# A change to a kernel

A Trainium2 kernel in raw Bass. Each change is traced through the code before it is run; then its result is given, and at the end why.

## The inputs

From the reference program:

~~~python
kernel_name = 'mk_cond_resid_d2_seqx_r4_ab7e6a'
_drawn_inputs = setup_inputs
def setup_inputs(seed: int=0):
    np.random.seed(seed)
    _w = jnp.asarray
    def _rec_inputs():
        import jax
        import jax.numpy as jnp
        _rk = jax.random.key(seed)
        x = -0.000125 + 0.9999 * jax.random.normal(jax.random.fold_in(_rk, 1), (8, 256, 256), jnp.float32)
        _lenS = 256 - jax.random.randint(jax.random.fold_in(_rk, 7), (8,), 0, max(1, 256 // 4) + 1, jnp.int32)
        _lenS2 = 256 - jax.random.randint(jax.random.fold_in(_rk, 8), (8,), 0, max(1, 256 // 4) + 1, jnp.int32)
        cond_1024 = -0.00493535 + 1.00056 * jax.random.normal(jax.random.fold_in(_rk, 11), (8, 256), jnp.float32)
        return (x, cond_1024)
    x, cond_1024 = _rec_inputs()
    def _L0_cond_setup():
        import jax, jax.numpy as jnp
        import numpy as np
        N, T, D, H = (64, 128, 256, 256)
        key = jax.random.key(seed)
        k1, k2, k3, k4 = jax.random.split(key, 4)
        x = jax.random.normal(k1, (N, T, D), dtype=jnp.float32)
        h0 = jax.random.normal(k2, (N, H), dtype=jnp.float32)
        Wx = jax.random.normal(k3, (D, H), dtype=jnp.float32) / np.sqrt(D)
        Wh = jax.random.normal(k4, (H, H), dtype=jnp.float32) / np.sqrt(H)
        b = jnp.zeros((H,), dtype=jnp.float32)
        return {'x': x, 'h0': h0, 'Wx': Wx, 'Wh': Wh, 'b': b}
    _L0_cond_all = _L0_cond_setup()
    _L0_cond_in = {k: v for k, v in _L0_cond_all.items() if k in ('Wx', 'Wh', 'b')}
    del _L0_cond_all
    def _L1_cond_setup():
        import jax, jax.numpy as jnp
        import numpy as np
        import math
        D = 256
        H = 256
        key = jax.random.key(seed)
        k1, k2, k3, k4 = jax.random.split(key, 4)
        x = jax.random.normal(k1, (64, 128, D), dtype=jnp.float32)
        h0 = jax.random.normal(k2, (64, H), dtype=jnp.float32)
        Wx = jax.random.normal(k3, (D, 4 * H), dtype=jnp.float32) / math.sqrt(D)
        Wh = jax.random.normal(k4, (H, 4 * H), dtype=jnp.float32) / math.sqrt(H)
        b = jnp.zeros((4 * H,), dtype=jnp.float32)
        return {'x': x, 'h0': h0, 'Wx': Wx, 'Wh': Wh, 'b': b}
    _L1_cond_all = _L1_cond_setup()
    _L1_cond_in = {k: v for k, v in _L1_cond_all.items() if k in ('Wx', 'Wh', 'b')}
    del _L1_cond_all
    return {'x': x, 'cond_1024': cond_1024, 'L0_cond_Wx': _L0_cond_in['Wx'], 'L0_cond_Wh': _L0_cond_in['Wh'], 'L0_cond_b': _L0_cond_in['b'], 'L1_cond_Wx': _L1_cond_in['Wx'], 'L1_cond_Wh': _L1_cond_in['Wh'], 'L1_cond_b': _L1_cond_in['b']}
def setup_inputs(seed=0):
    import zlib
    import numpy as np
    out = dict(_drawn_inputs(seed))
    spreads = {'L0_cond_b': (0.0, 0.1), 'L1_cond_b': (0.0, 0.285)}
    factors = {}
    for name, (base, spread) in spreads.items():
        noise = np.random.default_rng([zlib.crc32(name.encode()), seed]).standard_normal(out[name].shape)
        drawn = base * np.exp(spread * noise) if base else spread * noise
        out[name] = jnp.asarray(drawn.astype(out[name].dtype))
    for name, factor in factors.items():
        out[name] = (out[name] * factor).astype(out[name].dtype)
    return out
~~~

## The kernel

This version passes the check below.

~~~python
import concourse.bass as bass
from concourse import mybir
from contextlib import ExitStack
BATCH, T, D = 8, 256, 256
GATES = 4
TILES, LANES = 4, 32
HALVES = D // (TILES * LANES)
F = HALVES * LANES
PHASES = LANES // BATCH
GROUPS = T // PHASES
MAIN = 3 * F
SPARE = 32
WIDE = SPARE + F
SPLITS = 3
RING = 2
STEPS = RING * PHASES
LEAD = 2
LOOP_GROUPS = GROUPS - 2 * RING
def two_layer_program(nc, x, cond, rnn_wx_d, rnn_wh_d, rnn_b_d, lstm_wx_d, lstm_wh_d, lstm_b_d, out):
    fp32, bf16 = mybir.dt.float32, mybir.dt.bfloat16
    ALU = mybir.AluOpType
    TANH = mybir.ActivationFunctionType.Tanh
    COPY = mybir.ActivationFunctionType.Copy
    ctx = ExitStack()
    with ctx:
        def sbuf(name, shape, dtype=fp32):
            return ctx.enter_context(nc.sbuf_tensor(name, shape, dtype))
        def psum(name):
            return ctx.enter_context(nc.psum_tensor(name, [128, 512], fp32))
        def sem(name):
            return ctx.enter_context(nc.semaphore(name))
        rnn_wx = sbuf("rnn_wx", [128, HALVES, SPARE + TILES * F])
        rnn_wh = sbuf("rnn_wh", [128, HALVES, SPARE + TILES * F])
        lstm_wx = sbuf("lstm_wx", [128, HALVES, TILES, GATES * F])
        lstm_wh = sbuf("lstm_wh", [128, HALVES, TILES, GATES * F])
        rnn_b = sbuf("rnn_b", [128, HALVES])
        lstm_b = sbuf("lstm_b", [LANES * SPLITS, TILES * GATES * F])
        part = sbuf("part", [LANES * SPLITS, TILES * GATES * F], bf16)
        lstm_b_parts = sbuf("lstm_b_parts", [128, TILES, GATES * F], bf16)
        ones = sbuf("ones", [128, LANES], bf16)
        x_down = sbuf("x_down", [128, GROUPS, HALVES, LANES])
        cond_down = sbuf("cond_down", [128, HALVES, BATCH])
        x_in = sbuf("x_in", [128, RING, HALVES, LANES])
        x1_in = sbuf("x1_in", [128, RING, HALVES, LANES])
        rnn_h = sbuf("rnn_h", [128, STEPS, HALVES, LANES])
        lstm_h = sbuf("lstm_h", [128, PHASES, HALVES, LANES])
        rnn_z = sbuf("rnn_z", [128, HALVES, LANES])
        o_z = sbuf("o_z", [128, HALVES, LANES])
        gates = sbuf("gates", [128, 4 * HALVES, BATCH])
        tanh_o = sbuf("tanh_o", [128, HALVES, BATCH])
        terms = sbuf("terms", [128, 2 * HALVES, BATCH])
        y_down = sbuf("y_down", [128, RING, HALVES, LANES])
        rnn_acc = [psum(f"rnn_acc{r}") for r in range(RING)]
        lstm_acc = [psum(f"lstm_acc{r}") for r in range(RING)]
        o_acc = [psum(f"o_acc{r}") for r in range(RING)]
        lstm_z = psum("lstm_z")[:, 0:3 * HALVES * LANES].rearrange("q (k c) -> q k c", c=LANES)
        states = psum("states")[:, 0:2 * HALVES * BATCH].rearrange("q (k b) -> q k b", b=BATCH)
        new_c, tanh_c = states[:, 0:HALVES], states[:, HALVES:]
        x_loaded = sem("x_loaded")
        x_rest_loaded = sem("x_rest_loaded")
        cond_loaded = sem("cond_loaded")
        rnn_wx_loaded = sem("rnn_wx_loaded")
        rnn_wh_loaded = sem("rnn_wh_loaded")
        lstm_wx_loaded = sem("lstm_wx_loaded")
        lstm_wh_loaded = sem("lstm_wh_loaded")
        rnn_b_loaded = sem("rnn_b_loaded")
        lstm_b_loaded = sem("lstm_b_loaded")
        slot_free = [sem(f"slot_free{r}") for r in range(RING)]
        rnn_w_zeroed = sem("rnn_w_zeroed")
        b_zeroed = sem("b_zeroed")
        parts_zeroed = sem("parts_zeroed")
        b_step = sem("b_step")
        lstm_b_ready = sem("lstm_b_ready")
        ones_ready = sem("ones_ready")
        rnn_h_zeroed = sem("rnn_h_zeroed")
        lstm_h_zeroed = sem("lstm_h_zeroed")
        lstm_wx_scaled = sem("lstm_wx_scaled")
        lstm_wh_scaled = sem("lstm_wh_scaled")
        rnn_z_ready = sem("rnn_z_ready")
        rnn_z_turned = sem("rnn_z_turned")
        rnn_h_ready = sem("rnn_h_ready")
        x1_ready = sem("x1_ready")
        lstm_z_ready = sem("lstm_z_ready")
        lstm_z_turned = sem("lstm_z_turned")
        o_z_ready = sem("o_z_ready")
        o_z_turned = sem("o_z_turned")
        gates_ready = sem("gates_ready")
        terms_ready = sem("terms_ready")
        c_ready = sem("c_ready")
        tanh_c_ready = sem("tanh_c_ready")
        lstm_h_ready = sem("lstm_h_ready")
        y_ready = sem("y_ready")
        x_in_ready = sem("x_in_ready")
        FIRST_X = LEAD + 1
        def cols(p):
            return slice(BATCH * (p % PHASES), BATCH * (p % PHASES + 1))
        block = ctx.enter_context(nc.Block())
        @block.sync
        def _(sp):
            sp.dma_start(x_down[:, 0:FIRST_X], x[:, 0:FIRST_X]).then_inc(x_loaded, 16)
            sp.dma_start(rnn_wx[:, :, SPARE:], rnn_wx_d).then_inc(rnn_wx_loaded, 16)
            sp.dma_start(rnn_wh[:, :, SPARE:], rnn_wh_d).then_inc(rnn_wh_loaded, 16)
            sp.dma_start(lstm_wx[:], lstm_wx_d).then_inc(lstm_wx_loaded, 16)
            sp.dma_start(lstm_wh[:], lstm_wh_d).then_inc(lstm_wh_loaded, 16)
            sp.dma_start(x_down[:, FIRST_X:GROUPS], x[:, FIRST_X:GROUPS]).then_inc(x_rest_loaded, 16)
            def store(g, r):
                sp.wait_ge(y_ready, g * PHASES + PHASES)
                sp.dma_start(out[:, bass.ds(g, 1)], y_down[:, r:r + 1]).then_inc(slot_free[r], 16)
            with sp.Fori(0, GROUPS // RING) as n:
                for r in range(RING):
                    store(n * RING + r, r)
            for r in range(RING):
                sp.wait_ge(slot_free[r], 16 + 16 * GROUPS // RING)
        @block.gpsimd
        def _(pool):
            nc.gpsimd.memset(lstm_b_parts[:], 0.0).then_inc(parts_zeroed, 1)
            def add_x1(x_group, r, p):
                nc.gpsimd.tensor_tensor(x1_in[:, r, :, cols(p)], x_group[:, :, cols(p)],
                                        rnn_h[:, (PHASES * r + p + 1) % STEPS, :, cols(p + 1)],
                                        ALU.add).then_inc(x1_ready, 1)
            def copy_x(g, r):
                nc.gpsimd.tensor_copy(x_in[:, r], x_down[:, bass.ds(g, 1)].rearrange("q o k c -> q (o k) c")) \
                    .then_inc(x_in_ready, 1)
            def period(g, r, rnn=True, next_x=True):
                for p in range(PHASES):
                    if rnn:
                        if p == 0:
                            pool.wait_ge(x_in_ready, g + 1)
                            pool.wait_ge(x1_ready, (g + LEAD) * PHASES)
                        pool.wait_ge(rnn_h_ready, (g + LEAD) * PHASES + p + 2)
                        pool.wait_ge(y_ready, g * PHASES + p + 1)
                        add_x1(x_in[:, r], r, p)
                    if next_x and p == 0:
                        copy_x(g + LEAD + 1, (r + LEAD + 1) % RING)
            pool.wait_ge(x_loaded, 16)
            for g in range(LEAD):
                for p in range(PHASES):
                    pool.wait_ge(rnn_h_ready, g * PHASES + p + 2)
                    add_x1(x_down[:, g], g, p)
            copy_x(LEAD, 0)
            pool.wait_ge(x_rest_loaded, 16)
            with pool.Fori(0, LOOP_GROUPS // RING) as n:
                for r in range(RING):
                    period(n * RING + r, r)
            for g in range(LOOP_GROUPS, GROUPS - LEAD):
                period(g, g % RING, next_x=g + LEAD + 1 < GROUPS)
        @block.scalar
        def _(act):
            act.dma_start(cond_down[:], cond).then_inc(cond_loaded, 16)
            act.dma_start(rnn_b[:], rnn_b_d).then_inc(rnn_b_loaded, 16)
            act.wait_ge(b_zeroed, 1)
            for n in range(SPLITS):
                act.dma_start(lstm_b[LANES * n:LANES * n + 1], lstm_b_d).then_inc(lstm_b_loaded, 16)
            act.wait_ge(cond_loaded, 16)
            act.wait_ge(rnn_h_zeroed, 1)
            nc.scalar.activation(rnn_h[:, 0, :, cols(0)], cond_down[:], COPY).then_inc(rnn_h_ready, 1)
            def rnn_tanh(s, r, p):
                slot = (PHASES * r + p + 1) % STEPS
                act.wait_ge(rnn_z_turned, s + 1)
                for k in range(HALVES):
                    last = nc.scalar.activation(rnn_h[:, slot, k, cols(p + 1)], rnn_z[:, k, cols(p)], TANH,
                                                bias=rnn_b[:, k:k + 1])
                last.then_inc(rnn_h_ready, 1)
            def period(g, r, rnn=True):
                for p in range(PHASES):
                    t = g * PHASES + p
                    act.wait_ge(lstm_z_turned, t + 1)
                    nc.scalar.activation(gates[:, 0:3 * HALVES], lstm_z[:, :, cols(p)], TANH).then_inc(gates_ready, 1)
                    act.wait_ge(o_z_turned, t + 1)
                    nc.scalar.activation(tanh_o[:], o_z[:, :, cols(p)], TANH)
                    act.wait_ge(c_ready, t + 2)
                    nc.scalar.activation(tanh_c, new_c, TANH, scale=0.5).then_inc(tanh_c_ready, 1)
                    if rnn:
                        rnn_tanh((g + LEAD) * PHASES + p, r, p)
            act.wait_ge(rnn_b_loaded, 16)
            for s in range(STEPS):
                rnn_tanh(s, s // PHASES, s % PHASES)
            with act.Fori(0, LOOP_GROUPS // RING) as n:
                for r in range(RING):
                    period(n * RING + r, r)
            for g in range(LOOP_GROUPS, GROUPS):
                period(g, g % RING, rnn=g + LEAD < GROUPS)
        @block.vector
        def _(dve):
            nc.vector.memset(rnn_h[:], 0.0).then_inc(rnn_h_zeroed, 1)
            nc.vector.memset(lstm_b[:], 0.0).then_inc(b_zeroed, 1)
            nc.vector.memset(ones[:], 0.0).then_inc(ones_ready, 1)
            dve.wait_ge(ones_ready, 1)
            for n in range(SPLITS):
                nc.vector.memset(ones[LANES * n:LANES * n + 1], 1.0).then_inc(ones_ready, 1)
            nc.vector.memset(rnn_wx[:, :, 0:SPARE], 0.0).then_inc(rnn_w_zeroed, 1)
            nc.vector.memset(rnn_wh[:, :, 0:SPARE], 0.0).then_inc(rnn_w_zeroed, 1)
            nc.vector.memset(lstm_h[:], 0.0).then_inc(lstm_h_zeroed, 1)
            nc.vector.memset(gates[:, 3 * HALVES:], 0.0).then_inc(c_ready, 1)
            for r in range(RING):
                nc.vector.memset(y_down[:, r], 0.0).then_inc(slot_free[r], 16)
            dve.wait_ge(cond_loaded, 16)
            dve.wait_ge(lstm_h_zeroed, 1)
            nc.vector.tensor_scalar(lstm_h[:, 0, :, cols(0)], cond_down[:], 2.0, None, ALU.mult).then_inc(lstm_h_ready, 1)
            def rnn_turn(s, r):
                dve.wait_ge(rnn_z_ready, s + 1)
                nc.vector.transpose(rnn_z[:].rearrange("q k c -> q (k c)"), rnn_acc[r][:, SPARE:WIDE]).then_inc(rnn_z_turned, 1)
            def scale(w, sigmoid, tanh, signal):
                for columns, factor in ((slice(0, 2 * F), sigmoid), (slice(2 * F, MAIN), tanh),
                                        (slice(MAIN, GATES * F), sigmoid)):
                    if factor != 1.0:
                        nc.vector.tensor_scalar(w[:, :, columns], w[:, :, columns], factor, None, ALU.mult) \
                            .then_inc(signal, 1)
            def period(n, g, r, rnn=True):
                for p in range(PHASES):
                    t = g * PHASES + p
                    dve.wait_ge(lstm_z_ready, t + 1)
                    nc.vector.transpose(lstm_z.rearrange("q k c -> q (k c)"), lstm_acc[r][:, 0:MAIN]) \
                        .then_inc(lstm_z_turned, 1)
                    dve.wait_ge(o_z_ready, t + 1)
                    nc.vector.transpose(o_z[:].rearrange("q k c -> q (k c)"), o_acc[r][:, SPARE:WIDE]) \
                        .then_inc(o_z_turned, 1)
                    dve.wait_ge(gates_ready, t + 1)
                    nc.vector.scalar_tensor_tensor(out=terms[:], in0=gates[:, 0:2 * HALVES], scalar=1.0,
                                                   in1=gates[:, 2 * HALVES:4 * HALVES],
                                                   op0=ALU.add, op1=ALU.mult).then_inc(terms_ready, 1)
                    dve.wait_ge(terms_ready, t + 1)
                    def update_c(out):
                        return nc.vector.scalar_tensor_tensor(out=out, in0=terms[:, HALVES:], scalar=0.5,
                                                              in1=terms[:, 0:HALVES], op0=ALU.mult, op1=ALU.add)
                    update_c(new_c).then_inc(c_ready, 1)
                    update_c(gates[:, 3 * HALVES:])
                    dve.wait_ge(tanh_c_ready, t + 1)
                    h = lstm_h[:, (p + 1) % PHASES, :, cols(p + 1)]
                    nc.vector.scalar_tensor_tensor(out=h, in0=tanh_o[:], scalar=1.0,
                                                   in1=tanh_c, op0=ALU.add, op1=ALU.mult).then_inc(lstm_h_ready, 1)
                    if p == 0:
                        dve.wait_ge(slot_free[r], n * 16 + 16)
                    dve.wait_ge(x1_ready, t + 1)
                    dve.wait_ge(lstm_h_ready, t + 2)
                    nc.vector.scalar_tensor_tensor(out=y_down[:, r, :, cols(p)], in0=h, scalar=0.5,
                                                   in1=x1_in[:, r, :, cols(p)],
                                                   op0=ALU.mult, op1=ALU.add).then_inc(y_ready, 1)
                    if rnn:
                        rnn_turn((g + LEAD) * PHASES + p, r)
            chain = [0]
            def link(instruction):
                instruction.then_inc(b_step, 1)
                chain[0] += 1
                dve.wait_ge(b_step, chain[0])
            def split(n, b, parts, signal):
                row = slice(LANES * n, LANES * n + 1)
                if n + 1 < SPLITS:
                    link(nc.vector.tensor_copy(part[:, 0:b.shape[-1]], b))
                    nc.vector.tensor_copy(parts[row], part[row, 0:b.shape[-1]]).then_inc(signal, 1)
                    link(nc.vector.tensor_tensor(b, b, part[:, 0:b.shape[-1]], ALU.subtract))
                else:
                    nc.vector.tensor_copy(parts[row], b[row]).then_inc(signal, 1)
            b_gates = lstm_b[:].rearrange("q (j n) -> q j n", j=TILES)
            b_parts = lstm_b_parts[:].rearrange("q j n -> q (j n)")
            for s in range(STEPS):
                rnn_turn(s, s // PHASES)
                if s == 0:
                    dve.wait_ge(lstm_b_loaded, 16 * SPLITS)
                    link(nc.vector.tensor_scalar(b_gates[:, :, 0:2 * F], b_gates[:, :, 0:2 * F], 0.5, None, ALU.mult))
                    link(nc.vector.tensor_scalar(b_gates[:, :, MAIN:], b_gates[:, :, MAIN:], 0.5, None, ALU.mult))
                    dve.wait_ge(parts_zeroed, 1)
                if 1 <= s < 1 + SPLITS:
                    split(s - 1, lstm_b[:], b_parts, lstm_b_ready)
                if s == 4:
                    dve.wait_ge(lstm_wx_loaded, 16)
                    for k in range(HALVES):
                        scale(lstm_wx[:, k], 0.5, 1.0, lstm_wx_scaled)
                if s == 5:
                    dve.wait_ge(lstm_wh_loaded, 16)
                    for k in range(HALVES):
                        scale(lstm_wh[:, k], 0.25, 0.5, lstm_wh_scaled)
            with dve.Fori(0, LOOP_GROUPS // RING) as n:
                for r in range(RING):
                    period(n, n * RING + r, r)
            for g in range(LOOP_GROUPS, GROUPS):
                period(g // RING, g, g % RING, rnn=g + LEAD < GROUPS)
        @block.tensor
        def _(pe):
            def add_product(acc, stationary, columns, start=False):
                m = stationary.shape[-1]
                for j in range(TILES):
                    moving = columns(j)
                    last = nc.tensor.matmul(acc[LANES * j:LANES * j + m, 0:moving.shape[-1]], stationary, moving,
                                            start=start, stop=True, skip_group_check=True,
                                            tile_position=(0, LANES * j))
                return last
            def rnn_columns(w):
                return lambda j: w[:, F * j:F * j + WIDE]
            def main_columns(w):
                return lambda j: w[:, j, 0:MAIN]
            def o_columns(w):
                return lambda j: w[:, j, MAIN - SPARE:MAIN + F]
            def rnn_input(r, stationary):
                for k in range(HALVES):
                    add_product(rnn_acc[r], stationary[:, k], rnn_columns(rnn_wx[:, k]), start=k == 0)
            def lstm_input(r, k, acc, columns):
                add_product(acc[r], x1_in[:, r, k], columns(lstm_wx[:, k]), start=k == 0)
            def lstm_bias(r, acc, columns):
                add_product(acc[r], ones[:], columns(lstm_b_parts[:]))
            def rnn_step(s, r, p):
                slot, m = PHASES * r + p, BATCH * (p + 1)
                pe.wait_ge(rnn_h_ready, s + 1)
                for k in range(HALVES):
                    last = add_product(rnn_acc[r], rnn_h[:, slot, k, 0:m], rnn_columns(rnn_wh[:, k]))
                last.then_inc(rnn_z_ready, 1)
            def lstm_step(t, r, p):
                m = BATCH * (p + 1)
                pe.wait_ge(lstm_h_ready, t + 1)
                for acc, columns, signal in ((lstm_acc, main_columns, lstm_z_ready), (o_acc, o_columns, o_z_ready)):
                    for k in range(HALVES):
                        last = add_product(acc[r], lstm_h[:, p, k, 0:m], columns(lstm_wh[:, k]))
                    last.then_inc(signal, 1)
            def prepare_lstm(part, r):
                if part < HALVES:
                    lstm_input(r, part, lstm_acc, main_columns)
                elif part == HALVES:
                    for k in range(HALVES):
                        lstm_input(r, k, o_acc, o_columns)
                if part == 1:
                    lstm_bias(r, lstm_acc, main_columns)
                if part == 2:
                    lstm_bias(r, o_acc, o_columns)
            def period(g, r, rnn=True, next_rnn=True, next_lstm=True):
                nxt = (r + 1) % RING
                for p in range(PHASES):
                    lstm_step(g * PHASES + p, r, p)
                    if rnn:
                        rnn_step((g + LEAD) * PHASES + p, r, p)
                    if next_lstm:
                        if p == 0:
                            pe.wait_ge(x1_ready, (g + 2) * PHASES)
                        prepare_lstm(p, nxt)
                    if next_rnn and p == PHASES - 1:
                        pe.wait_ge(x_in_ready, g + 2)
                        rnn_input(nxt, x_in[:, nxt])
            pe.wait_ge(x_loaded, 16)
            pe.wait_ge(rnn_w_zeroed, 2)
            pe.wait_ge(rnn_wx_loaded, 16)
            rnn_input(0, x_down[:, 0])
            rnn_input(1, x_down[:, 1])
            pe.wait_ge(rnn_wh_loaded, 16)
            for s in range(STEPS):
                rnn_step(s, s // PHASES, s % PHASES)
                if s == PHASES:
                    rnn_input(0, x_down[:, LEAD])
                    pe.wait_ge(lstm_wx_scaled, 2 * HALVES)
                    pe.wait_ge(x1_ready, PHASES)
                if s == PHASES + 1:
                    pe.wait_ge(lstm_b_ready, SPLITS)
                    pe.wait_ge(ones_ready, 1 + SPLITS)
                if s >= PHASES:
                    prepare_lstm(s - PHASES, 0)
            pe.wait_ge(lstm_wh_scaled, 3 * HALVES)
            with pe.Fori(0, LOOP_GROUPS // RING) as n:
                for r in range(RING):
                    period(n * RING + r, r)
            for g in range(LOOP_GROUPS, GROUPS):
                period(g, g % RING, rnn=g + LEAD < GROUPS, next_rnn=g + LEAD + 1 < GROUPS,
                       next_lstm=g + 1 < GROUPS)
def kernel(x, cond_1024, L0_cond_Wx, L0_cond_Wh, L0_cond_b, L1_cond_Wx, L1_cond_Wh, L1_cond_b):
    import numpy as np
    import concourse.bacc as bacc
    from concourse.bass_utils import run_bass_kernel_spmd
    def down(a):
        return a.reshape(TILES, HALVES, LANES, *a.shape[1:]).swapaxes(1, 2).reshape(TILES * LANES, HALVES, *a.shape[1:])
    def by_tile(w):
        w = w.reshape(*w.shape[:-1], -1, TILES, F)
        w = w[..., [0, 1, 3, 2], :, :] if w.shape[-3] == GATES else w
        w = np.moveaxis(w, -2, -3)
        return w.reshape(*w.shape[:-3], TILES, -1)
    def weights(w):
        return by_tile(down(np.asarray(w)))
    xt = np.asarray(x).reshape(BATCH, GROUPS, PHASES, D).transpose(3, 1, 2, 0).reshape(D, GROUPS, LANES)
    arrays = {
        "x": down(xt).transpose(0, 2, 1, 3),
        "cond": down(np.asarray(cond_1024).T),
        "rnn_wx": down(np.asarray(L0_cond_Wx)), "rnn_wh": down(np.asarray(L0_cond_Wh)),
        "rnn_b": down(np.asarray(L0_cond_b)),
        "lstm_wx": weights(L1_cond_Wx), "lstm_wh": weights(L1_cond_Wh),
        "lstm_b": by_tile(np.asarray(L1_cond_b)[None]).reshape(1, -1),
    }
    arrays = {f"{name}_dram": np.ascontiguousarray(a) for name, a in arrays.items()}
    nc = bacc.Bacc("TRN2", target_bir_lowering=False, num_devices=1)
    args = [nc.dram_tensor(name, a.shape, mybir.dt.from_np(a.dtype), kind="ExternalInput").ap()
            for name, a in arrays.items()]
    out = nc.dram_tensor("y_dram", (TILES * LANES, GROUPS, HALVES, LANES), mybir.dt.float32, kind="ExternalOutput").ap()
    two_layer_program(nc, *args, out)
    got = run_bass_kernel_spmd(nc, [arrays], core_ids=[0]).results[0]["y_dram"]
    got = got.reshape(TILES, LANES, GROUPS, HALVES, PHASES, BATCH).transpose(5, 2, 4, 0, 3, 1)
    return np.ascontiguousarray(got.reshape(BATCH, T, D))
~~~

## The check

Each version is built for the chip and then run in the instruction-level simulator with its race detector on. The run must end, and the outputs must be finite and agree with the reference within bounds. A version can fail by a data race, a semaphore race, a deadlock, NaN or inf, wrong values, a read of memory that it has not written, or a refusal by the build. The simulator fills memory that was never written with NaN and refuses most reads of bytes that still belong to an earlier tile.

## Change 1, to the kernel above

~~~diff
--- before.py
+++ after.py
@@ -14,7 +14,7 @@
 SPLITS = 3
 RING = 2
 STEPS = RING * PHASES
-LEAD = 2
+LEAD = 6
 LOOP_GROUPS = GROUPS - 2 * RING
 def two_layer_program(nc, x, cond, rnn_wx_d, rnn_wh_d, rnn_b_d, lstm_wx_d, lstm_wh_d, lstm_b_d, out):
     fp32, bf16 = mybir.dt.float32, mybir.dt.bfloat16
@@ -34,8 +34,8 @@
         lstm_wx = sbuf("lstm_wx", [128, HALVES, TILES, GATES * F])
         lstm_wh = sbuf("lstm_wh", [128, HALVES, TILES, GATES * F])
         rnn_b = sbuf("rnn_b", [128, HALVES])
-        lstm_b = sbuf("lstm_b", [LANES * SPLITS, TILES * GATES * F])
-        part = sbuf("part", [LANES * SPLITS, TILES * GATES * F], bf16)
+        lstm_b = sbuf("lstm_b", [TILES, GATES * F])
+        b_split = sbuf("b_split", [TILES, SPLITS, GATES * F], bf16)
         lstm_b_parts = sbuf("lstm_b_parts", [128, TILES, GATES * F], bf16)
         ones = sbuf("ones", [128, LANES], bf16)
         x_down = sbuf("x_down", [128, GROUPS, HALVES, LANES])
@@ -67,7 +67,6 @@
         lstm_b_loaded = sem("lstm_b_loaded")
         slot_free = [sem(f"slot_free{r}") for r in range(RING)]
         rnn_w_zeroed = sem("rnn_w_zeroed")
-        b_zeroed = sem("b_zeroed")
         parts_zeroed = sem("parts_zeroed")
         b_step = sem("b_step")
         lstm_b_ready = sem("lstm_b_ready")
@@ -91,9 +90,11 @@
         lstm_h_ready = sem("lstm_h_ready")
         y_ready = sem("y_ready")
         x_in_ready = sem("x_in_ready")
-        FIRST_X = LEAD + 1
+        FIRST_X = 3
         def cols(p):
             return slice(BATCH * (p % PHASES), BATCH * (p % PHASES + 1))
+        def place(s):
+            return s // PHASES % RING, s % PHASES
         block = ctx.enter_context(nc.Block())
         @block.sync
         def _(sp):
@@ -114,54 +115,54 @@
         @block.gpsimd
         def _(pool):
             nc.gpsimd.memset(lstm_b_parts[:], 0.0).then_inc(parts_zeroed, 1)
-            def add_x1(x_group, r, p):
+            pool.wait_ge(parts_zeroed, 1)
+            pool.wait_ge(b_step, 1 + 2 * SPLITS)
+            for n in range(SPLITS):
+                pool.dma_start(lstm_b_parts[LANES * n:LANES * n + 1], b_split[:, n]).then_inc(lstm_b_ready, 16)
+            def add_x1(x_group, s):
+                r, p = place(s)
                 nc.gpsimd.tensor_tensor(x1_in[:, r, :, cols(p)], x_group[:, :, cols(p)],
-                                        rnn_h[:, (PHASES * r + p + 1) % STEPS, :, cols(p + 1)],
-                                        ALU.add).then_inc(x1_ready, 1)
+                                        rnn_h[:, (s + 1) % STEPS, :, cols(p + 1)], ALU.add).then_inc(x1_ready, 1)
             def copy_x(g, r):
                 nc.gpsimd.tensor_copy(x_in[:, r], x_down[:, bass.ds(g, 1)].rearrange("q o k c -> q (o k) c")) \
                     .then_inc(x_in_ready, 1)
-            def period(g, r, rnn=True, next_x=True):
-                for p in range(PHASES):
-                    if rnn:
-                        if p == 0:
-                            pool.wait_ge(x_in_ready, g + 1)
-                            pool.wait_ge(x1_ready, (g + LEAD) * PHASES)
-                        pool.wait_ge(rnn_h_ready, (g + LEAD) * PHASES + p + 2)
-                        pool.wait_ge(y_ready, g * PHASES + p + 1)
-                        add_x1(x_in[:, r], r, p)
-                    if next_x and p == 0:
-                        copy_x(g + LEAD + 1, (r + LEAD + 1) % RING)
+            def period(g, r, steps=PHASES, next_x=True):
+                for p in range(steps):
+                    if p == 2:
+                        pool.wait_ge(x_in_ready, g + 2)
+                        pool.wait_ge(x1_ready, (g + 2) * PHASES)
+                    pool.wait_ge(rnn_h_ready, g * PHASES + p + LEAD + 2)
+                    add_x1(x_in[:, place(PHASES * r + p + LEAD)[0]], PHASES * r + p + LEAD)
+                    if next_x and p == 2:
+                        copy_x(g + 3, (r + 1) % RING)
             pool.wait_ge(x_loaded, 16)
-            for g in range(LEAD):
-                for p in range(PHASES):
-                    pool.wait_ge(rnn_h_ready, g * PHASES + p + 2)
-                    add_x1(x_down[:, g], g, p)
-            copy_x(LEAD, 0)
+            for s in range(LEAD):
+                pool.wait_ge(rnn_h_ready, s + 2)
+                add_x1(x_down[:, s // PHASES], s)
+            copy_x(1, 1)
+            copy_x(2, 0)
             pool.wait_ge(x_rest_loaded, 16)
             with pool.Fori(0, LOOP_GROUPS // RING) as n:
                 for r in range(RING):
                     period(n * RING + r, r)
-            for g in range(LOOP_GROUPS, GROUPS - LEAD):
-                period(g, g % RING, next_x=g + LEAD + 1 < GROUPS)
+            for g in range(LOOP_GROUPS, GROUPS - 1):
+                period(g, g % RING, steps=min(PHASES, T - LEAD - g * PHASES), next_x=g + 3 < GROUPS)
         @block.scalar
         def _(act):
             act.dma_start(cond_down[:], cond).then_inc(cond_loaded, 16)
             act.dma_start(rnn_b[:], rnn_b_d).then_inc(rnn_b_loaded, 16)
-            act.wait_ge(b_zeroed, 1)
-            for n in range(SPLITS):
-                act.dma_start(lstm_b[LANES * n:LANES * n + 1], lstm_b_d).then_inc(lstm_b_loaded, 16)
+            act.dma_start(lstm_b[:], lstm_b_d).then_inc(lstm_b_loaded, 16)
             act.wait_ge(cond_loaded, 16)
             act.wait_ge(rnn_h_zeroed, 1)
             nc.scalar.activation(rnn_h[:, 0, :, cols(0)], cond_down[:], COPY).then_inc(rnn_h_ready, 1)
-            def rnn_tanh(s, r, p):
-                slot = (PHASES * r + p + 1) % STEPS
-                act.wait_ge(rnn_z_turned, s + 1)
+            def rnn_tanh(done, s):
+                p = s % PHASES
+                act.wait_ge(rnn_z_turned, done)
                 for k in range(HALVES):
-                    last = nc.scalar.activation(rnn_h[:, slot, k, cols(p + 1)], rnn_z[:, k, cols(p)], TANH,
+                    last = nc.scalar.activation(rnn_h[:, (s + 1) % STEPS, k, cols(p + 1)], rnn_z[:, k, cols(p)], TANH,
                                                 bias=rnn_b[:, k:k + 1])
                 last.then_inc(rnn_h_ready, 1)
-            def period(g, r, rnn=True):
+            def period(g, r, rnn_steps=PHASES):
                 for p in range(PHASES):
                     t = g * PHASES + p
                     act.wait_ge(lstm_z_turned, t + 1)
@@ -170,20 +171,19 @@
                     nc.scalar.activation(tanh_o[:], o_z[:, :, cols(p)], TANH)
                     act.wait_ge(c_ready, t + 2)
                     nc.scalar.activation(tanh_c, new_c, TANH, scale=0.5).then_inc(tanh_c_ready, 1)
-                    if rnn:
-                        rnn_tanh((g + LEAD) * PHASES + p, r, p)
+                    if p < rnn_steps:
+                        rnn_tanh(t + LEAD + 1, PHASES * r + p + LEAD)
             act.wait_ge(rnn_b_loaded, 16)
-            for s in range(STEPS):
-                rnn_tanh(s, s // PHASES, s % PHASES)
+            for s in range(LEAD):
+                rnn_tanh(s + 1, s)
             with act.Fori(0, LOOP_GROUPS // RING) as n:
                 for r in range(RING):
                     period(n * RING + r, r)
             for g in range(LOOP_GROUPS, GROUPS):
-                period(g, g % RING, rnn=g + LEAD < GROUPS)
+                period(g, g % RING, rnn_steps=T - LEAD - g * PHASES)
         @block.vector
         def _(dve):
             nc.vector.memset(rnn_h[:], 0.0).then_inc(rnn_h_zeroed, 1)
-            nc.vector.memset(lstm_b[:], 0.0).then_inc(b_zeroed, 1)
             nc.vector.memset(ones[:], 0.0).then_inc(ones_ready, 1)
             dve.wait_ge(ones_ready, 1)
             for n in range(SPLITS):
@@ -197,16 +197,17 @@
             dve.wait_ge(cond_loaded, 16)
             dve.wait_ge(lstm_h_zeroed, 1)
             nc.vector.tensor_scalar(lstm_h[:, 0, :, cols(0)], cond_down[:], 2.0, None, ALU.mult).then_inc(lstm_h_ready, 1)
-            def rnn_turn(s, r):
-                dve.wait_ge(rnn_z_ready, s + 1)
-                nc.vector.transpose(rnn_z[:].rearrange("q k c -> q (k c)"), rnn_acc[r][:, SPARE:WIDE]).then_inc(rnn_z_turned, 1)
+            def rnn_turn(done, s):
+                dve.wait_ge(rnn_z_ready, done)
+                nc.vector.transpose(rnn_z[:].rearrange("q k c -> q (k c)"), rnn_acc[place(s)[0]][:, SPARE:WIDE]) \
+                    .then_inc(rnn_z_turned, 1)
             def scale(w, sigmoid, tanh, signal):
                 for columns, factor in ((slice(0, 2 * F), sigmoid), (slice(2 * F, MAIN), tanh),
                                         (slice(MAIN, GATES * F), sigmoid)):
                     if factor != 1.0:
                         nc.vector.tensor_scalar(w[:, :, columns], w[:, :, columns], factor, None, ALU.mult) \
                             .then_inc(signal, 1)
-            def period(n, g, r, rnn=True):
+            def period(n, g, r, rnn_steps=PHASES):
                 for p in range(PHASES):
                     t = g * PHASES + p
                     dve.wait_ge(lstm_z_ready, t + 1)
@@ -236,45 +237,34 @@
                     nc.vector.scalar_tensor_tensor(out=y_down[:, r, :, cols(p)], in0=h, scalar=0.5,
                                                    in1=x1_in[:, r, :, cols(p)],
                                                    op0=ALU.mult, op1=ALU.add).then_inc(y_ready, 1)
-                    if rnn:
-                        rnn_turn((g + LEAD) * PHASES + p, r)
+                    if p < rnn_steps:
+                        rnn_turn(t + LEAD + 1, PHASES * r + p + LEAD)
             chain = [0]
             def link(instruction):
                 instruction.then_inc(b_step, 1)
                 chain[0] += 1
                 dve.wait_ge(b_step, chain[0])
-            def split(n, b, parts, signal):
-                row = slice(LANES * n, LANES * n + 1)
+            dve.wait_ge(lstm_b_loaded, 16)
+            for gates_of_b in (lstm_b[:, 0:2 * F], lstm_b[:, MAIN:]):
+                link(nc.vector.tensor_scalar(gates_of_b, gates_of_b, 0.5, None, ALU.mult))
+            for n in range(SPLITS):
+                link(nc.vector.tensor_copy(b_split[:, n], lstm_b[:]))
                 if n + 1 < SPLITS:
-                    link(nc.vector.tensor_copy(part[:, 0:b.shape[-1]], b))
-                    nc.vector.tensor_copy(parts[row], part[row, 0:b.shape[-1]]).then_inc(signal, 1)
-                    link(nc.vector.tensor_tensor(b, b, part[:, 0:b.shape[-1]], ALU.subtract))
-                else:
-                    nc.vector.tensor_copy(parts[row], b[row]).then_inc(signal, 1)
-            b_gates = lstm_b[:].rearrange("q (j n) -> q j n", j=TILES)
-            b_parts = lstm_b_parts[:].rearrange("q j n -> q (j n)")
-            for s in range(STEPS):
-                rnn_turn(s, s // PHASES)
-                if s == 0:
-                    dve.wait_ge(lstm_b_loaded, 16 * SPLITS)
-                    link(nc.vector.tensor_scalar(b_gates[:, :, 0:2 * F], b_gates[:, :, 0:2 * F], 0.5, None, ALU.mult))
-                    link(nc.vector.tensor_scalar(b_gates[:, :, MAIN:], b_gates[:, :, MAIN:], 0.5, None, ALU.mult))
-                    dve.wait_ge(parts_zeroed, 1)
-                if 1 <= s < 1 + SPLITS:
-                    split(s - 1, lstm_b[:], b_parts, lstm_b_ready)
-                if s == 4:
+                    link(nc.vector.tensor_tensor(lstm_b[:], lstm_b[:], b_split[:, n], ALU.subtract))
+            for s in range(LEAD):
+                rnn_turn(s + 1, s)
+                if s == 2:
                     dve.wait_ge(lstm_wx_loaded, 16)
                     for k in range(HALVES):
                         scale(lstm_wx[:, k], 0.5, 1.0, lstm_wx_scaled)
-                if s == 5:
+                if s >= 4:
                     dve.wait_ge(lstm_wh_loaded, 16)
-                    for k in range(HALVES):
-                        scale(lstm_wh[:, k], 0.25, 0.5, lstm_wh_scaled)
+                    scale(lstm_wh[:, s - 4], 0.25, 0.5, lstm_wh_scaled)
             with dve.Fori(0, LOOP_GROUPS // RING) as n:
                 for r in range(RING):
                     period(n, n * RING + r, r)
             for g in range(LOOP_GROUPS, GROUPS):
-                period(g // RING, g, g % RING, rnn=g + LEAD < GROUPS)
+                period(g // RING, g, g % RING, rnn_steps=T - LEAD - g * PHASES)
         @block.tensor
         def _(pe):
             def add_product(acc, stationary, columns, start=False):
@@ -294,15 +284,17 @@
             def rnn_input(r, stationary):
                 for k in range(HALVES):
                     add_product(rnn_acc[r], stationary[:, k], rnn_columns(rnn_wx[:, k]), start=k == 0)
-            def lstm_input(r, k, acc, columns):
-                add_product(acc[r], x1_in[:, r, k], columns(lstm_wx[:, k]), start=k == 0)
-            def lstm_bias(r, acc, columns):
-                add_product(acc[r], ones[:], columns(lstm_b_parts[:]))
-            def rnn_step(s, r, p):
-                slot, m = PHASES * r + p, BATCH * (p + 1)
-                pe.wait_ge(rnn_h_ready, s + 1)
+            def lstm_bias(r):
+                for acc, columns in ((lstm_acc, main_columns), (o_acc, o_columns)):
+                    add_product(acc[r], ones[:], columns(lstm_b_parts[:]), start=True)
+            def lstm_input(r, k):
+                for acc, columns in ((lstm_acc, main_columns), (o_acc, o_columns)):
+                    add_product(acc[r], x1_in[:, r, k], columns(lstm_wx[:, k]))
+            def rnn_step(ready, s):
+                r, p = place(s)
+                pe.wait_ge(rnn_h_ready, ready)
                 for k in range(HALVES):
-                    last = add_product(rnn_acc[r], rnn_h[:, slot, k, 0:m], rnn_columns(rnn_wh[:, k]))
+                    last = add_product(rnn_acc[r], rnn_h[:, s % STEPS, k, 0:BATCH * (p + 1)], rnn_columns(rnn_wh[:, k]))
                 last.then_inc(rnn_z_ready, 1)
             def lstm_step(t, r, p):
                 m = BATCH * (p + 1)
@@ -311,52 +303,43 @@
                     for k in range(HALVES):
                         last = add_product(acc[r], lstm_h[:, p, k, 0:m], columns(lstm_wh[:, k]))
                     last.then_inc(signal, 1)
-            def prepare_lstm(part, r):
-                if part < HALVES:
-                    lstm_input(r, part, lstm_acc, main_columns)
-                elif part == HALVES:
-                    for k in range(HALVES):
-                        lstm_input(r, k, o_acc, o_columns)
-                if part == 1:
-                    lstm_bias(r, lstm_acc, main_columns)
-                if part == 2:
-                    lstm_bias(r, o_acc, o_columns)
-            def period(g, r, rnn=True, next_rnn=True, next_lstm=True):
-                nxt = (r + 1) % RING
+            def period(g, r, rnn_steps=PHASES, next_rnn=True, next_lstm=True):
                 for p in range(PHASES):
-                    lstm_step(g * PHASES + p, r, p)
-                    if rnn:
-                        rnn_step((g + LEAD) * PHASES + p, r, p)
-                    if next_lstm:
-                        if p == 0:
-                            pe.wait_ge(x1_ready, (g + 2) * PHASES)
-                        prepare_lstm(p, nxt)
-                    if next_rnn and p == PHASES - 1:
+                    t = g * PHASES + p
+                    lstm_step(t, r, p)
+                    if p < rnn_steps:
+                        rnn_step(t + LEAD + 1, PHASES * r + p + LEAD)
+                    if next_rnn and p == 0:
                         pe.wait_ge(x_in_ready, g + 2)
-                        rnn_input(nxt, x_in[:, nxt])
+                        rnn_input(r, x_in[:, r])
+                    if next_lstm and p == 1:
+                        lstm_bias((r + 1) % RING)
+                    if next_lstm and p == 2:
+                        pe.wait_ge(x1_ready, (g + 2) * PHASES)
+                    if next_lstm and p >= 2:
+                        lstm_input((r + 1) % RING, p - 2)
             pe.wait_ge(x_loaded, 16)
             pe.wait_ge(rnn_w_zeroed, 2)
             pe.wait_ge(rnn_wx_loaded, 16)
             rnn_input(0, x_down[:, 0])
             rnn_input(1, x_down[:, 1])
             pe.wait_ge(rnn_wh_loaded, 16)
-            for s in range(STEPS):
-                rnn_step(s, s // PHASES, s % PHASES)
-                if s == PHASES:
-                    rnn_input(0, x_down[:, LEAD])
+            for s in range(LEAD):
+                rnn_step(s + 1, s)
+                if s == PHASES - 1:
+                    pe.wait_ge(ones_ready, 1 + SPLITS)
+                    pe.wait_ge(lstm_b_ready, 16 * SPLITS)
+                    lstm_bias(0)
                     pe.wait_ge(lstm_wx_scaled, 2 * HALVES)
+                if s >= PHASES:
                     pe.wait_ge(x1_ready, PHASES)
-                if s == PHASES + 1:
-                    pe.wait_ge(lstm_b_ready, SPLITS)
-                    pe.wait_ge(ones_ready, 1 + SPLITS)
-                if s >= PHASES:
-                    prepare_lstm(s - PHASES, 0)
+                    lstm_input(0, s - PHASES)
             pe.wait_ge(lstm_wh_scaled, 3 * HALVES)
             with pe.Fori(0, LOOP_GROUPS // RING) as n:
                 for r in range(RING):
                     period(n * RING + r, r)
             for g in range(LOOP_GROUPS, GROUPS):
-                period(g, g % RING, rnn=g + LEAD < GROUPS, next_rnn=g + LEAD + 1 < GROUPS,
+                period(g, g % RING, rnn_steps=T - LEAD - g * PHASES, next_rnn=g + 2 < GROUPS,
                        next_lstm=g + 1 < GROUPS)
 def kernel(x, cond_1024, L0_cond_Wx, L0_cond_Wh, L0_cond_b, L1_cond_Wx, L1_cond_Wh, L1_cond_b):
     import numpy as np
@@ -378,7 +361,7 @@
         "rnn_wx": down(np.asarray(L0_cond_Wx)), "rnn_wh": down(np.asarray(L0_cond_Wh)),
         "rnn_b": down(np.asarray(L0_cond_b)),
         "lstm_wx": weights(L1_cond_Wx), "lstm_wh": weights(L1_cond_Wh),
-        "lstm_b": by_tile(np.asarray(L1_cond_b)[None]).reshape(1, -1),
+        "lstm_b": by_tile(np.asarray(L1_cond_b)),
     }
     arrays = {f"{name}_dram": np.ascontiguousarray(a) for name, a in arrays.items()}
     nc = bacc.Bacc("TRN2", target_bir_lowering=False, num_devices=1)
~~~

### Trace

1. Hunks in order.
- Constants: `LEAD` goes 2 to 6 and now counts steps.
- Buffers: `lstm_b` becomes [4, 256]; `part` goes; `b_split` [4, 3, 256] bf16 arrives. `b_zeroed` goes. `FIRST_X` stays 3. `place(s)` gives (ring slot, phase).
- Pool: three DMAs fill rows 0, 32, 64 of `lstm_b_parts`; `add_x1` is indexed by step; the `y_ready` wait goes; the `x_in_ready` and `x1_ready` waits move from p == 0 to p == 2; the prologue copies groups 1 and 2.
- ACT: one bias load; `rnn_tanh(done, s)`; six prologue steps.
- DVE: the split is done up front; weight scaling is re-placed; turns run 6 ahead.
- PE: the bias starts each LSTM bank, inputs follow at p 2 and 3, and `rnn_input(r, x_in[:, r])` is at p 0.
- Host: the bias is shaped (4, 256).

2. Bias path. The host reshapes 1024 to (4, 4, 64), swaps the last gates and moves the tile axis first: (4, 256), matching `lstm_b`. Links on `b_step`: 2 scalings, 3 copies, 2 subtractions = 7 = `1 + 2 * SPLITS`. Each link waits for itself, so each subtraction sees its copy. Pool waits for `parts_zeroed`, then for 7, then issues three DMAs; PE waits for 48. The rest of each row block is zero, and `ones` is 1 only in rows 0, 32, 64, so the contraction gives the sum of the three parts.

3. Is each DMA legal? The source is [4, 256] over four partitions, the destination [1, 4, 256] in one. Both hold 1024 bf16 elements, with partitions in dim 0, and no cast. Whether the builder accepts differing ranks with equal counts is not visible, and the Trainium skill does not say; this stays a doubt and not a finding.

4. Accumulation flags. `lstm_bias` has `start=True` with m = 32, on a different quadrant per j, so each start clears only its own bank and quadrant. `lstm_input` and `lstm_step` then add. In period g at p = 1, bank `(r+1) % 2` was last read by the transposes of step 4g-1. PE has waited for `lstm_h_ready` 4g+2, which comes from DVE after step 4g. The overwrite is therefore ordered.

5. RNN banks. At period g, p = 0, PE runs `rnn_step` for s = 4g+6 (group g+1, other bank), then starts group g+2 in bank r. The last turn of bank r is s = 4g+3. The `rnn_step` wait is `rnn_h_ready` 4g+7, meaning tanh of s = 4g+5 is complete, so turn 4g+3 is too. First use at p = 2 is s = 4g+8, correct for bank r.

6. `rnn_h` reuse. At t, ACT writes slot (t+7) % 8, last holding index t-1. Pool read that in add t-2, and DVE's y(t-2) waited for `x1_ready` t-1. ACT's wait for turn t+6 follows y(t) on DVE. Columns agree modulo 4, so the zero columns stay zero. `rnn_z` is safe: turn s+1 needs PE step s+1, which needs tanh s.

7. The removed `y_ready` wait. Pool's add for s = t+6 overwrites the slot of step t-2. Its `rnn_h_ready` t+8 comes from tanh t+6, from turn t+6, which DVE issues after y(t). VectorE is strict FIFO, and y(t-2) precedes h(t-1), whose completion DVE waits for through `lstm_h_ready`. PE's `lstm_input` reads of that slot precede the `rnn_step` in the chain. This removal holds.

8. `x_in` in steady state. The copy of group k raises `x_in_ready` to k. Period g adds group g+1 at p 0, 1 and group g+2 at p 2, 3. At p = 2 it waits for g+2, and for `x1_ready` 4g+8 before `copy_x(g + 3, (r + 1) % RING)` overwrites group g+1. PE read group g+1 in period g-1. For g = 20: group 21 was covered at g = 19, p = 2 by the wait for 21. That is ordered.

9. Does the same cover exist for g = 0? No earlier period exists. Pool's order is `copy_x(1, 1)`, `copy_x(2, 0)`, wait `x_rest_loaded`, then period 0, p = 0: wait `rnn_h_ready` 8, then `add_x1(x_in[:, 1], 6)`. Columns 16:24 of `x_in[:, 1]` were written by `copy_x(1, 1)`. The first `x_in_ready` wait on Pool comes at p = 2.

10. Could `rnn_h_ready` 8 imply the copy? It comes from tanh 6, turn 6 and PE `rnn_step(7, 6)`. PE issues that before `pe.wait_ge(x_in_ready, 2)`, so it carries nothing. DVE's y(0) waits for `x1_ready` 1, an add issued before the copies. `x_rest_loaded` is a DMA issued by SP with no Pool input. No completion edge reaches the read. For s = 7, PE step 7 follows the `x_in_ready` 2 wait, so only s = 6 is open.

11. Does Pool's own order close it? The Trainium skill's GPSIMD page says completion gates a waiter on the semaphore and does not hold back the next Pool instruction; the stale read it reports is of another core's partitions, whereas here each core reads its own. In silicon terms the hazard is thus weaker. But a checker that orders by completed increments has none here, and the old code did place `pool.wait_ge(x_in_ready, g + 1)` before exactly this read, `add_x1(x_in[:, r], r, p)`.

12. Tail and counts. rnn steps for g = 60..63: 10, 6, 2, -2, ending at s = 255. Pool runs 4, 4, 2. Last copy is group 63 at g = 60; g = 61 waits for 63, met. Scaling: wx 2 x 2 = 4, wh 3 x 2 = 6, matching the waits. At PE s = 3 the bias wait depends on DVE links issued before any turn, so there is no cycle. `lstm_input(0, k)` at s = 4, 5 waits for `x1_ready` 4, served by Pool after tanh 3. No deadlock appears.

13. Weighing: arithmetic, slots and cross-engine order hold. The one gap is the first-trip Pool read of `x_in[:, 1]` at s = 6, after an unwaited Pool copy. It is structural, independent of timing, so a detector that demands a wait for a same-engine write then read should report it. The rank difference in the bias DMA is a smaller risk. The forecast is a data race.

Verdict before the run: it fails with a data race (chance of passing: 19 in 100).

### Result

The version failed with a data race.

~~~text
RaceCondition: Single-core race (core 0)
READ(x_in) without proper synchronization with prior op WRITE(x_in) which is Pool instruction #16, but this READ is only synchronized with Pool instructions through #13.
Prior Instruction I-112 :  PL TensorCopy out=[dt.float32@x_in_set+64:[[128, 128], [1, 64]]] in=[dt.float32@x_down_set+64:[[4096, 128], [1, 64]]]  update:S[x_in_ready]++1
Current Instruction I-127 :  PL TensorTensor wait:S[rnn_h_ready]>=R[Pool_tmp_124] out=[dt.float32@x1_in_set+80:[[128, 128], [32, 2], [1, 8]]] in=[dt.float32@x_in_set+80:[[128, 128], [32, 2], [1, 8]], dt.float32@rnn_h_set+472:[[512, 128], [32, 2], [1, 8]]] op=AluOpType.add  update:S[x1_ready]++1
~~~

## Trying a fix

Steps 9 and 10 found this: Pool instruction #16, I-112, is `copy_x(1, 1)` writing `x_in` from 64. I-127 is add s = 6 reading from 80, synchronized only through #13. Waiting for both prologue copies before the loop supplies the missing first-trip edge.

~~~diff
--- before.py
+++ after.py
@@ -142,4 +142,5 @@
             copy_x(1, 1)
             copy_x(2, 0)
+            pool.wait_ge(x_in_ready, 2)
             pool.wait_ge(x_rest_loaded, 16)
             with pool.Fori(0, LOOP_GROUPS // RING) as n:
~~~

The two prologue copies raise `x_in_ready` to exactly 2, so the new wait is reachable and puts both writes before add 6. Later periods are covered by the previous period's wait at p == 2. No count or buffer changes, and Pool waits only on its own earlier work, so no cycle arises. What remains is a second fault hidden by the first, such as wrong bias values from the DMA between four partitions and one. Chance of passing: 88 in 100.

The patched version passed the check.

The pass confirms that the one missing edge was the whole fault for this check: the bias DMA between four partitions and one, left as a risk, built and gave values within bounds. The patched version was not run on a chip. The patch cures the fault and keeps the change. It orders slightly more than add 6 needs: that add now also waits for the copy of group 2, which Pool itself first reads at s = 8.

## Why change 1 failed

The rule that decides the case comes from the message: in this check, a Pool read needs a completion edge from an earlier Pool write of the same bytes, and program order on Pool is not one. Before the change, `pool.wait_ge(x_in_ready, g + 1)` at p == 0 gave that edge on the first trip too.

The chip case is not settled. Both operands start at partition 0, so each Q7 core reads partitions that it wrote itself, and the Trainium skill's GPSIMD page describes stale reads for a different core.

The trace in hindsight. Steps 9 and 10 decided it and hold: the missing edge is the one that the run reported. Step 3 left the unequal ranks of the bias DMA open; the patched version built and gave agreeing outputs, so the build and simulator accept them.

To carry over. When a change moves a wait later in a loop body, run the first trip by hand: check that each read now ahead of the wait, of data the prologue wrote, still has a completion edge from that write, directly or through another engine's wait.
